# A change to a kernel

A Trainium2 kernel in raw Bass. Each change is traced through the code before it is run; then its result is given, and at the end why.

## The inputs

From the reference program:

~~~python
kernel_name = 'mk_perceiver_d2_seqx_r2_9aad09'
~~~

The reference program's inputs, by name, type and shape:

~~~text
x: float32 [16, 64, 512]
ctx_512: float32 [16, 1601, 256]
L0_xattn_Wq: float32 [512, 512]
L0_xattn_bq: float32 [512]
L0_xattn_Wk: float32 [256, 512]
L0_xattn_bk: float32 [512]
L0_xattn_Wv: float32 [256, 512]
L0_xattn_bv: float32 [512]
L0_xattn_Wo: float32 [512, 512]
L0_xattn_bo: float32 [512]
L0_attn_W_logA: float32 [16, 1, 32]
L0_attn_b_logA: float32 [16, 1]
L0_attn_W_XBC: float32 [16, 160, 32]
L0_attn_b_XBC: float32 [16, 160]
L0_attn_W_gate: float32 [16, 32, 32]
L0_attn_b_gate: float32 [16, 32]
L0_attn_W_out: float32 [512, 512]
L0_attn_b_out: float32 [512]
L0_ffn_router_w: float32 [16, 512]
L0_ffn_router_b: float32 [16]
L0_ffn_w1: float32 [2048, 512]
L0_ffn_b1: float32 [2048]
L0_ffn_w2: float32 [512, 2048]
L0_ffn_b2: float32 [512]
L1_xattn_Wq: float32 [512, 512]
L1_xattn_bq: float32 [512]
L1_xattn_Wk: float32 [256, 512]
L1_xattn_bk: float32 [512]
L1_xattn_Wv: float32 [256, 512]
L1_xattn_bv: float32 [512]
L1_attn_Wq: float32 [512, 64]
L1_attn_Wk: float32 [512, 64]
L1_attn_Wv: float32 [512, 512]
L1_ffn_w_gate: float32 [1536, 512]
L1_ffn_w_up: float32 [1536, 512]
L1_ffn_w_down: float32 [512, 1536]
~~~

## The kernel

This version passes the check below. Parts that the changes do not touch are left out, as marked.

~~~python
from contextlib import ExitStack
import numpy as np
import concourse.bass as bass
from concourse import mybir
F32 = mybir.dt.float32
BF16 = mybir.dt.bfloat16
ALU = mybir.AluOpType
ACT = mybir.ActivationFunctionType
AX = mybir.AxisListType.X
P = 128
B, L, D = 16, 64, 512
TOK = B * L
# ... lines 13 to 15 left out
KC = CD // P
H, DH = 16, D // 16
NPAIR = H // 2
KTILES = [(n, min(P, NK - n)) for n in range(0, NK, P)]
CHUNKS = [(n, min(512, NK - n)) for n in range(0, NK, 512)]
NTG = 4
TGROUPS = [KTILES[4 * j:4 * j + 4] for j in range(NTG)]
QW = 401
QUARTERS = [(0, QW)] + [(QW + (QW - 1) * c, QW - 1) for c in range(3)]
NKP = 4 * QW
PTILES = [(n, min(P, NKP - n)) for n in range(0, NKP, P)]
PGROUPS = [PTILES[4 * j:4 * j + 4] for j in range(NTG)]
NROW = 4
ROWS = P // NROW
WKW = (2 * NROW - 1) * ROWS
# ... lines 31 to 37 left out
class Kit:
    def __init__(self, nc, d, out):
# ... lines 40 to 43 left out
        self.queries = nc.dram_tensor("q_rows", (B, P // 4, 4 * 2 * KD * L), BF16, kind="Internal").ap()
# ... lines 45 to 50 left out
    def sem(self, ctx, name):
        self.used.append(self.nc.alloc_semaphore(name=name))
# ... lines 53 to 82 left out
        before = NT if self.loaded else 0
# ... lines 84 to 131 left out
def constants(k, ident, tri, low):
    nc = k.nc
    with ExitStack() as ctx:
# ... lines 135 to 138 left out
        def _(pool):
            pool.memset(ident[:], 0.0).then_inc(s_set, 1)
            pool.memset(tri[:], 1.0).then_inc(s_set, 1)
            pool.memset(low[:], 0.0).then_inc(s_set, 1)
# ... lines 143 to 148 left out
            pool.affine_select(out=tri[:, L:P], in_=tri[:, L:P], compare_op=ALU.is_ge, fill=0.0, base=-L,
                               pattern=[[0, P - L]], channel_multiplier=1).then_inc(s_done, 1)
            pool.affine_select(out=low[:], in_=low[:], compare_op=ALU.is_ge, fill=FAR, base=0,
                               pattern=[[-1, P]], channel_multiplier=1).then_inc(s_done, 1)
            pool.wait_ge(s_done, 4)
            pool.affine_select(out=low[:, 0:L], in_=low[:, 0:L], compare_op=ALU.is_ge, fill=FAR, base=L - 1,
                               pattern=[[0, L]], channel_multiplier=-1).then_inc(s_done, 1)
            pool.wait_ge(s_done, 5)
def cross0_queries(k, ident, qT, wk, wv, bk):
    nc, d = k.nc, k.d
    with ExitStack() as ctx:
        x = k.sb(ctx, "q0_x", [P, NT, D])
        xT = k.sb(ctx, "q0_xT", [P, KD, TOK])
        wq = k.sb(ctx, "q0_wq", [P, KD, D])
        bq = k.sb(ctx, "q0_bq", [P, KD])
        qf = k.sb(ctx, "q0_qf", [P, 2, 512])
        wkf = k.sb(ctx, "q0_wkf", [P, KC, KD * WKW])
        wvf = k.sb(ctx, "q0_wvf", [P, KC, D])
        banks = [k.ps(ctx, f"q0_bank{n}", [P, 512]) for n in range(4)]
        s_x = k.sem(ctx, "q0_x_in")
        s_x2 = k.sem(ctx, "q0_x_in2")
        s_w = k.sem(ctx, "q0_w_in")
        s_wkv = k.sem(ctx, "q0_wkv_in")
        s_split = k.sem(ctx, "q0_split")
        s_q = k.sem(ctx, "q0_q_done")
        s_qf = k.sem(ctx, "q0_qf_done")
        s_hi = k.sem(ctx, "q0_hi_done")
        s_lo = k.sem(ctx, "q0_lo_done")
        norm = Norm(k, ctx, "q0", x, ident, banks[0:2], xT,
                    lambda t: (s_x, 16) if t < NT // 2 else (s_x2, 16))
        block = ctx.enter_context(nc.Block())
        xv = d["x"].rearrange("(t p) n -> p t n", p=P)
        groups = [(m, c) for m in range(KD) for c in range(TOK // 512)]
        @block.sync
        def _(sp):
            sp.dma_start(x[:, 0:NT // 2, :], xv[:, 0:NT // 2, :]).then_inc(s_x, 16)
            sp.dma_start(x[:, NT // 2:NT, :], xv[:, NT // 2:NT, :]).then_inc(s_x2, 16)
            sp.dma_start(wq[:], d["L0_xattn_Wq"].rearrange("(j p) n -> p j n", p=P)).then_inc(s_w, 16)
            sp.dma_start(bq[:], d["L0_xattn_bq"]).then_inc(s_w, 16)
            sp.dma_start(wkf[:], d["L0_xattn_Wk"].rearrange("(j p) n -> p j n", p=P)).then_inc(s_wkv, 16)
            sp.dma_start(wvf[:], d["L0_xattn_Wv"].rearrange("(j p) n -> p j n", p=P)).then_inc(s_wkv, 16)
            sp.dma_start(bk[:], d["L0_xattn_bk"]).then_inc(s_wkv, 16)
            sp.wait_ge(s_wkv, 48)
        @block.vector
        def _(dve):
            norm.on_vector(dve)
            dve.wait_ge(s_wkv, 48)
            for w, f in ((wk, wkf), (wv, wvf)):
                dve.tensor_copy(w[:, 0], f[:]).then_inc(s_split, 1)
            dve.wait_ge(s_split, 2)
            for w, f in ((wk, wkf), (wv, wvf)):
                dve.tensor_tensor(w[:, 1], f[:], w[:, 0], ALU.subtract).then_inc(s_split, 1)
            for n, (m, c) in enumerate(groups):
                dve.wait_ge(s_q, n + 1)
                dve.tensor_scalar(qf[:, n % 2, :], banks[2 + n % 2][:], bq[:, m:m + 1], float(DH) ** -0.5,
                                  ALU.add, ALU.mult).then_inc(s_qf, 1)
                half = qT[:, 8 * c:8 * c + 8, :, m, :]
                src = qf[:, n % 2, :].rearrange("p (b q) -> p b q", q=L)
                dve.wait_ge(s_qf, n + 1)
                dve.tensor_copy(half[:, :, 0, :], src).then_inc(s_hi, 1)
                dve.wait_ge(s_hi, n + 1)
                dve.tensor_tensor(half[:, :, 1, :], src, half[:, :, 0, :], ALU.subtract).then_inc(s_lo, 1)
        @block.scalar
        def _(act):
            norm.on_scalar(nc, act)
        @block.tensor
        def _(pe):
            norm.on_tensor(pe)
            pe.wait_ge(s_w, 32)
            pe.wait_ge(norm.s_xT, NT)
            for n, (m, c) in enumerate(groups):
                if n >= 2:
                    pe.wait_ge(s_qf, n - 1)
                for j in range(KD):
                    last = pe.matmul(banks[2 + n % 2][:], wq[:, j, m * P:(m + 1) * P],
                                     xT[:, j, 512 * c:512 * c + 512], start=(j == 0), stop=(j == KD - 1))
                last.then_inc(s_q, 1)
PROJ = []
for _kind, _n in (("K", 0), ("K", 1), ("V", 0), ("K", 2), ("V", 1), ("K", 3), ("V", 2), ("V", 3)):
    if _kind == "K":
        PROJ += [("K", _n, m) for m in range(KD)]
    else:
        PROJ += [("V", (min(P * t + P, NKP) - 1) // QW, t) for t in ((0, 1, 2), (3, 4, 5), (6, 7, 8), (9, 10, 11, 12))[_n]]
NPROJ = len(PROJ)
CUTS = [0, 4, 8, 11, 15, 18, 22, 25, NPROJ]
# ... lines 234 to 239 stand in the diff
LAST_USE = [max(n for n in range(NPROJ) if (PROJ[n][1] == c if PROJ[n][0] == "K" else P * PROJ[n][2] < QW * (c + 1)))
            for c in range(4)]
# ... lines 242 to 250 stand in the diff
    return slots
# ... lines 252 to 263 stand in the diff
            g += 1
            groups += 1
def ring_number(b, n):
    return n if b == 0 else next(g for p in range(NPAIR) for e, g, _ in ring_events(b - 1, p) if e == ("proj", n))
def cross0_batches(k, ident, qT, wk, wv, bk, catT, bvT, wo):
    nc, d = k.nc, k.d
    with ExitStack() as ctx:
        stage = k.sb(ctx, "x0_stage", [P, 2, KC, QW])
        chi = k.sb(ctx, "x0_ctx_hi", [P, KC, NKP], BF16)
        clo = k.sb(ctx, "x0_ctx_lo", [P, KC, NKP], BF16)
        qp = k.sb(ctx, "x0_q_rows", [P, 2, 4, 2, KD, L], BF16)
        kT = k.sb(ctx, "x0_kT", [P, 2, 2, KD, NKP], BF16)
        v = k.sb(ctx, "x0_v", [P, 2, 2, NPT, D], BF16)
        prob = k.sb(ctx, "x0_prob", [P, 2, NKP])
        pT = k.sb(ctx, "x0_pT", [P, 2, 2, NPT, P], BF16)
        spare = k.x[:].rearrange("p t n -> p (t n)")
        ph = spare[:, 0:2 * NKT].bitcast(BF16).rearrange("p (u h n) -> p u h n", u=2, h=2)
        nmax = k.sb(ctx, "x0_negmax", [P, 2])
        rsum = k.sb(ctx, "x0_rowsum", [P, 4])
        rinv = k.sb(ctx, "x0_rowinv", [P, 4])
        o = spare[:, 2 * NKT:2 * NKT + 2 * NPAIR * DH].rearrange("p (u a d) -> p u a d", u=2, a=NPAIR)
        zero = k.sb(ctx, "x0_zero", [P, KC])
        score = k.ps(ctx, "x0_score", [P, 2048])
        scores = score[:].rearrange("p (c n) -> p c n", c=4)[:, :, 0:QW]
        ring = [k.ps(ctx, f"x0_ring{n}", [P, 512]) for n in range(RING)]
        pv = k.ps(ctx, "x0_pv", [P, 512])
        ctx_in = [k.sem(ctx, f"x0_ctx_in{n}") for n in range(2)]
        spilled = k.sem(ctx, "x0_q_spilled")
        qp_in = [k.sem(ctx, f"x0_qp_in{n}") for n in range(2)]
        set_done = k.sem(ctx, "x0_set")
        set_pad = k.sem(ctx, "x0_pad_set")
        set_ph = k.sem(ctx, "x0_prob_pad_set")
        chi_done = k.sem(ctx, "x0_chi_done")
        clo_done = k.sem(ctx, "x0_clo_done")
        ring_full = k.sem(ctx, "x0_ring_full")
        hi_done = k.sem(ctx, "x0_hi_done")
        ring_free = k.sem(ctx, "x0_ring_free")
        s_done = k.sem(ctx, "x0_scores_done")
        max_done = k.sem(ctx, "x0_max_done")
        exp_done = k.sem(ctx, "x0_exp_done")
        ph_done = k.sem(ctx, "x0_prob_high_done")
        pl_done = k.sem(ctx, "x0_prob_low_done")
        th_in = [k.sem(ctx, f"x0_turned_high_in{n}") for n in range(2)]
        tl_in = [k.sem(ctx, f"x0_turned_low_in{n}") for n in range(2)]
        pv_done = k.sem(ctx, "x0_pv_done")
        inv_done = k.sem(ctx, "x0_inv_done")
        o_done = k.sem(ctx, "x0_o_done")
        wo_in = k.sem(ctx, "x0_wo_in")
        s_cat = k.sem(ctx, "x0_cat_done")
        block = ctx.enter_context(nc.Block())
        ctxT = d["ctxT"].rearrange("b (j p) n -> p b j n", p=P)
        PAIRS = NPAIR * B
        @block.sync
        def _(sp):
            def load_chunk(b, c, ready):
                if b >= B:
                    return
                if ready is not None:
                    sp.wait_ge(clo_done, ready)
                n0, n = QUARTERS[c]
                sp.dma_start(stage[:, c % 2, :, 0:n], ctxT[:, b, :, n0:n0 + n]).then_inc(ctx_in[c % 2], 16)
            def load_queries(b, free):
                if b >= B:
                    return
                if free is not None:
                    sp.wait_ge(s_done, free)
                for r in range(4):
                    sp.dma_start(qp[32 * r:32 * r + 32, b % 2].rearrange("p a h m q -> p (a h m q)"),
                                 k.queries[b]).then_inc(qp_in[b % 2], 16)
            load_chunk(0, 0, None)
            load_chunk(0, 1, None)
            for a in range(4):
                sp.dma_start(k.queries[:, :, 512 * a:512 * a + 512].rearrange("b p n -> p b n"),
                             qT[32 * a:32 * a + 32].rearrange("p b h m q -> p b (h m q)")).then_inc(spilled, 16)
            load_chunk(0, 2, 1)
            load_chunk(0, 3, 2)
            sp.wait_ge(spilled, 64)
            load_queries(0, None)
            load_queries(1, None)
            load_chunk(1, 0, 3)
# ... lines 344 to 347 left out
            for b in range(B):
                for p in range(NPAIR):
                    g = NPAIR * b + p
                    u = g % 2
                    sp.wait_ge(ph_done, g + 1)
                    if g >= 2:
                        sp.wait_ge(pv_done, g - 1)
                    sp.dma_start(pT[:, u, 0], ph[:, u, 0], transpose=True).then_inc(th_in[u], 16)
                    sp.wait_ge(pl_done, g + 1)
                    sp.dma_start(pT[:, u, 1], ph[:, u, 1], transpose=True).then_inc(tl_in[u], 16)
                    if p == 1:
                        load_chunk(b + 2, 0, 4 * b + 7)
                    if p == 2 and b:
                        load_queries(b + 1, NPAIR * b)
# ... lines 362 to 369 left out
        def _(pool):
            pool.memset(chi[:, :, QW - 1:NKP], 0.0).then_inc(set_done, 1)
            pool.memset(clo[:, :, QW - 1:NKP], 0.0).then_inc(set_done, 1)
            pool.memset(zero[:], 0.0).then_inc(set_done, 1)
            pool.wait_ge(set_done, 3)
            def high_part(b, c, ready):
                n = QUARTERS[c][1]
                pool.wait_ge(ctx_in[c % 2], 16 * (2 * b + (c // 2 + 1)))
                pool.wait_ge(ring_full, ready)
                pool.tensor_tensor(chi[:, :, QW * c:QW * c + n], stage[:, c % 2, :, 0:n],
                                   zero[:].unsqueeze(2).broadcast_to([P, KC, n]), ALU.add).then_inc(chi_done, 1)
            def low_part(b, c):
                n = QUARTERS[c][1]
                at = slice(QW * c, QW * c + n)
                pool.wait_ge(chi_done, 4 * b + c + 1)
                pool.tensor_tensor(clo[:, :, at], stage[:, c % 2, :, 0:n], chi[:, :, at],
                                   ALU.subtract).then_inc(clo_done, 1)
            for c in range(4):
                low_part(0, c)
            pool.wait_ge(spilled, 64)
            for u in range(2):
                for h in range(2):
                    pool.memset(ph[:, u, h, NKP:NKT], 0.0).then_inc(set_ph, 1)
            for c in range(2):
                high_part(1, c, ring_number(0, LAST_USE[c]) + 1)
                low_part(1, c)
            splits = {0: [("high", 1, 2)], 1: [("low", 1, 2)], 2: [("high", 1, 3)], 3: [("low", 1, 3)],
                      5: [("high", 2, 0)], 6: [("low", 2, 0)], 7: [("high", 2, 1), ("low", 2, 1)]}
            for b in range(B):
                for p in range(NPAIR):
                    g = NPAIR * b + p
                    for part, ahead, c in splits.get(p, ()):
                        if b + ahead < B:
                            if part == "high":
                                high_part(b + ahead, c, ring_number(b + ahead - 1, LAST_USE[c]) + 1)
                            else:
                                low_part(b + ahead, c)
                    pool.wait_ge(ph_done, g + 1)
                    if g >= 2:
                        pool.wait_ge(tl_in[g % 2], 16 * (g // 2))
                    pool.tensor_tensor(ph[:, g % 2, 1, 0:NKP], prob[:, g % 2, :], ph[:, g % 2, 0, 0:NKP],
                                       ALU.subtract).then_inc(pl_done, 1)
        @block.tensor
        def _(pe):
            def wait_bank(g):
                if g >= RING:
                    pe.wait_ge(ring_free, g - RING + 1)
            def project(n, b_next, g):
                kind, c, m = PROJ[n]
                if all(PROJ[i][1] < c for i in range(n)):
                    pe.wait_ge(clo_done, 4 * b_next + c + 1)
                wait_bank(g)
                bank = ring[g % RING]
                steps = [(hl_w, src, j) for hl_w, src in ((0, chi), (1, chi), (0, clo)) for j in range(KC)]
                for i, (hl_w, src, j) in enumerate(steps):
                    if kind == "K":
                        w0 = WKW * m + ROWS * (-turned(c) % NROW)
                        n0, w = QW * c, QUARTERS[c][1]
                        out_, lhs, rhs = bank[:, 0:w], wk[:, hl_w, j, w0:w0 + P], src[:, j, n0:n0 + w]
                    else:
                        k0, kw = PTILES[m]
                        out_, lhs, rhs = bank[0:kw, :], src[:, j, k0:k0 + kw], wv[:, hl_w, j, :]
                    last = pe.matmul(out_, lhs, rhs, start=(i == 0), stop=(i == len(steps) - 1))
                last.then_inc(ring_full, 1)
            def scores_of(b, p):
                par = b % 2
                if p == 0:
                    pe.wait_ge(qp_in[par], 64 * (b // 2 + 1))
                    pe.wait_ge(ring_free, ring_number(b, LAST_KEYS) + 1)
                    if b == 0:
                        pe.wait_ge(set_pad, 3)
                if b or p:
                    pe.wait_ge(exp_done, NPAIR * b + p)
                for i, (hq, hk) in enumerate(((0, 0), (1, 0), (0, 1))):
                    for c, (n0, w) in enumerate(QUARTERS):
                        for u in range(2):
                            a = 2 * (p % 2) + u
                            rows = slice(ROWS * ((a + turned(c)) % NROW), ROWS * ((a + turned(c)) % NROW) + ROWS)
                            last = pe.matmul(score[L * u:L * u + L, 512 * c:512 * c + w],
                                             qp[rows, par, a, hq, p // 2, :],
# ... lines 450 to 471 stand in the diff
                for h in range(2):
                    last = pe.transpose(ring[g % RING][:, P * h:P * h + P],
                                        o[:, b % 2, 4 * h:4 * h + 4, :].rearrange("p a d -> p (a d)"), ident[:])
                last.then_inc(ring_full, 1)
            for n in range(NPROJ):
                project(n, 0, n)
            for b, plan in enumerate(PLANS):
                for p in range(len(plan)):
                    if b < B:
                        scores_of(b, p)
# ... lines 482 to 489 stand in the diff
        def _(act):
            def project_hi(n, par, g):
                kind, c, m = PROJ[n]
                act.wait_ge(ring_full, g + 1)
                if kind == "K":
                    n0, w = QW * c, QUARTERS[c][1]
                    nc.scalar.activation(kT[:, par, 0, m, n0:n0 + w], ring[g % RING][:, 0:w], ACT.Identity,
                                         bias=bk[:, KD * turned(c) + m:KD * turned(c) + m + 1]).then_inc(hi_done, 1)
                else:
                    kw = PTILES[m][1]
                    nc.scalar.copy(v[0:kw, par, 0, m, :], ring[g % RING][0:kw, :]).then_inc(hi_done, 1)
            def scaled(g):
                pp, opar = g % NPAIR, g // NPAIR % 2
                act.wait_ge(inv_done, g + 1)
                act.wait_ge(pv_done, g + 1)
                nc.scalar.activation(o[0:L, opar, pp, :], pv[0:L, 0:DH], ACT.Copy, scale=rinv[0:L, g % 4:g % 4 + 1])
                nc.scalar.activation(o[L:P, opar, pp, :], pv[L:P, DH:2 * DH], ACT.Copy,
                                     scale=rinv[L:P, g % 4:g % 4 + 1]).then_inc(o_done, 1)
            def exps(g):
                act.wait_ge(max_done, g + 1)
                if g >= 2:
                    act.wait_ge(pl_done, g - 1)
                nc.scalar.activation(prob[:, g % 2, :].rearrange("p (c n) -> p c n", n=QW), scores, ACT.Exp,
                                     bias=nmax[:, g % 2:g % 2 + 1],
                                     accum_out=rsum[:, g % 4:g % 4 + 1]).then_inc(exp_done, 1)
            def high(g):
                act.wait_ge(exp_done, g + 1)
                if g >= 2:
                    act.wait_ge(th_in[g % 2], 16 * (g // 2))
                elif g == 0:
                    act.wait_ge(set_ph, 4)
                nc.scalar.copy(ph[:, g % 2, 0, 0:NKP], prob[:, g % 2, :]).then_inc(ph_done, 1)
            for n in range(NPROJ):
                project_hi(n, 0, n)
            for b, plan in enumerate(PLANS):
                for p in range(len(plan)):
                    pair = NPAIR * b + p
                    if 3 <= pair:
                        scaled(pair - 3)
                    todo = [exps, high] if b < B else []
                    seen = 0
                    for e, g, vector in ring_events(b, p):
                        if g is None:
                            continue
                        if seen == EXP_AFTER and todo:
                            todo.pop(0)(pair)
                        elif seen == EXP_AFTER + 2 and todo:
                            todo.pop(0)(pair)
                        seen += 1
                        if vector or e[0] == "out":
                            continue
                        act.wait_ge(hi_done, g)
                        project_hi(e[1], 1 - b % 2, g)
                    for do in todo:
                        do(pair)
        @block.vector
        def _(dve):
            def split_chunk(b, c):
                n = QUARTERS[c][1]
                dve.wait_ge(ctx_in[c % 2], 16 * (2 * b + (c // 2 + 1)))
                dve.tensor_copy(chi[:, :, QW * c:QW * c + n], stage[:, c % 2, :, 0:n]).then_inc(chi_done, 1)
            def project_hi(n, par, g):
                kind, c, m = PROJ[n]
                dve.wait_ge(ring_full, g + 1)
                if kind == "K":
                    n0, w = QW * c, QUARTERS[c][1]
                    dve.tensor_scalar(kT[:, par, 0, m, n0:n0 + w], ring[g % RING][:, 0:w],
                                      bk[:, KD * turned(c) + m:KD * turned(c) + m + 1], None, ALU.add).then_inc(hi_done, 1)
                else:
                    kw = PTILES[m][1]
                    dve.tensor_copy(v[0:kw, par, 0, m, :], ring[g % RING][0:kw, :]).then_inc(hi_done, 1)
            def project_lo(n, par, g):
                kind, c, m = PROJ[n]
                dve.wait_ge(hi_done, g + 1)
                if kind == "K":
                    n0, w = QW * c, QUARTERS[c][1]
                    dve.scalar_tensor_tensor(
                        kT[:, par, 1, m, n0:n0 + w], ring[g % RING][:, 0:w],
                        bk[:, KD * turned(c) + m:KD * turned(c) + m + 1],
                        kT[:, par, 0, m, n0:n0 + w], ALU.add, ALU.subtract).then_inc(ring_free, 1)
                else:
                    kw = PTILES[m][1]
                    dve.tensor_tensor(v[0:kw, par, 1, m, :], ring[g % RING][0:kw, :], v[0:kw, par, 0, m, :],
                                      ALU.subtract).then_inc(ring_free, 1)
            def inverse(g):
                dve.wait_ge(exp_done, g + 1)
                if g >= 4:
                    dve.wait_ge(o_done, g - 3)
                dve.reciprocal(rinv[:, g % 4:g % 4 + 1], rsum[:, g % 4:g % 4 + 1]).then_inc(inv_done, 1)
            for c in range(1, 4):
                dve.memset(score[:, 512 * c + QW - 1:512 * c + QW], FAR).then_inc(set_pad, 1)
            dve.wait_ge(set_pad, 3)
            dve.wait_ge(set_done, 3)
            split_chunk(0, 0)
            split_chunk(0, 1)
            for n in range(NPROJ):
                if n in (4, 11):
                    split_chunk(0, 2 if n == 4 else 3)
                project_lo(n, 0, n)
            for b, plan in enumerate(PLANS):
                for p in range(len(plan)):
                    pair = NPAIR * b + p
                    if b < B:
# ... lines 593 to 595 left out
                    for e, g, vector in ring_events(b, p):
                        if e[0] == "proj":
# ... lines 598 to 600 left out
                        elif e[0] == "out":
                            dve.wait_ge(ring_full, g + 1)
                            tok = slice(L * e[1], L * e[1] + L)
                            for n in range(4):
                                dve.tensor_scalar(catT[:, n // 2, n % 2, tok], ring[g % RING][:, L * n:L * n + L],
                                                  bvT[:, n:n + 1], None, ALU.add).then_inc((hi_done, s_cat, s_cat, ring_free)[n], 1)
                    if b < B:
# ... lines 608 to 646 left out
def state_space(k, ident, tri, x):
    nc, d = k.nc, k.d
    with ExitStack() as ctx:
        xT = k.sb(ctx, "m_xT", [P, KD, TOK])
        wB = k.sb(ctx, "m_wB", [P, NPAIR, 2 * NS])
        wC = k.sb(ctx, "m_wC", [P, NPAIR, 2 * NS])
# ... lines 653 to 656 left out
        bB = k.sb(ctx, "m_bB", [P, NPAIR])
        bC = k.sb(ctx, "m_bC", [P, NPAIR])
# ... lines 659 to 664 left out
        bT = k.sb(ctx, "m_bT", [P, NPAIR, TOK])
        cT = k.sb(ctx, "m_cT", [P, NPAIR, TOK])
# ... lines 667 to 710 left out
        projections = [(w, dst, pr, c) for w, dst in ((0, bT), (1, cT)) for pr in range(NPAIR) for c in range(2)]
# ... lines 712 to 743 left out
        def _(pe):
# ... lines 745 to 753 left out
            for n, (w, dst, pr, c) in enumerate(projections):
# ... lines 755 to 782 left out
            def products(n):
                t, g = units[n]
                pe.wait_ge(s_mix, n + 1)
                if n == 0:
                    pe.wait_ge(s_xn, NT)
                if n >= 2:
                    pe.wait_ge(s_yg, n - 1)
                for a in range(4):
                    last = pe.matmul(banks[6 + n % 2][32 * a:32 * a + 32, 0:P],
                                     xn[:, t, P * g + 32 * a:P * g + 32 * a + 32], mix[:, n % 2, a, :],
                                     start=True, stop=True)
                last.then_inc(s_y, 1)
            for n, (t, g) in enumerate(units):
# ... lines 796 to 805 left out
                if n >= 2:
                    products(n - 2)
# ... lines 808 to 813 left out
            products(len(units) - 2)
            products(len(units) - 1)
# ... lines 816 to 824 left out
        def _(act):
# ... lines 826 to 829 left out
            for n, (w, dst, pr, c) in enumerate(projections):
# ... lines 831 to 836 left out
            for n in range(len(units)):
# ... lines 838 to 840 left out
                nc.scalar.activation(dec[:, n % 2], banks[n % 2][:].rearrange("p (a i) -> p a i", a=4), ACT.Exp,
                                     scale=-1.0).then_inc(s_dec, 1)
        @block.vector
        def _(dve):
# ... lines 845 to 894 left out
            for n, (t, g) in enumerate(units):
# ... lines 896 to 905 left out
class Split:
# ... lines 907 to 916 left out
    def on_sync(self, sp):
        for n, (src, _, _) in enumerate(self.pieces):
# ... lines 919 to 925 left out
    def low_on_gpsimd(self, pool):
        for n, (_, hi, lo) in enumerate(self.pieces):
# ... lines 928 to 932 left out
def block_ffn(k, ident, x):
    nc, d = k.nc, k.d
    F = NB * BW
    with ExitStack() as ctx:
# ... lines 937 to 994 left out
        def _(pool):
# ... lines 996 to 1003 left out
            for n, (blk, c) in enumerate(groups):
# ... lines 1005 to 1012 left out
        def _(pe):
# ... lines 1014 to 1021 left out
            def hidden(n):
# ... lines 1023 to 1025 left out
                for i, (hw, hx) in enumerate(TERMS):
# ... lines 1027 to 1058 left out
            for t in range(NT):
                if t >= 2:
                    pe.wait_ge(s_out, t - 1)
                for i, (hh, hw) in enumerate(TERMS):
# ... lines 1063 to 1070 left out
        def _(act):
            def high(n):
# ... lines 1073 to 1081 left out
            for n, (blk, c) in enumerate(groups):
# ... lines 1083 to 1087 left out
                if n >= 1:
                    high(n - 1)
                for i in dq.turns(n - 1):
                    dq.high_on_scalar(act, i)
            high(len(groups) - 1)
# ... lines 1093 to 1096 left out
        def _(dve):
# ... lines 1098 to 1137 left out
            for n, (blk, c) in enumerate(groups):
# ... lines 1139 to 1171 left out
def cross1_queries(k, ident, x, qk, cq, cT, cT_in, cn, cn_in):
    nc, d = k.nc, k.d
    with ExitStack() as ctx:
# ... lines 1175 to 1210 left out
        def _(pe):
# ... lines 1212 to 1214 left out
            for n, (m, c) in enumerate(groups):
# ... lines 1216 to 1227 left out
            for n, (m, c) in enumerate(kgroups):
# ... lines 1229 to 1238 left out
        def _(dve):
# ... lines 1240 to 1243 left out
            for n, (m, c) in enumerate(groups):
# ... lines 1245 to 1250 left out
            for n, (m, c) in enumerate(kgroups):
# ... lines 1252 to 1254 left out
def cross1_batches(k, ident, x, qk, cq, cT, cT_in, cn, cn_in):
    nc, d = k.nc, k.d
    with ExitStack() as ctx:
# ... lines 1258 to 1260 left out
        pT = k.sb(ctx, "y_pT", [P, NTG, 512])
# ... lines 1262 to 1265 left out
        rinv = k.sb(ctx, "y_rinv", [P, 1])
        score = k.ps(ctx, "y_score", [P, 2048])
        tb = [k.ps(ctx, f"y_turn{n}", [P, 512]) for n in range(2)]
        pv = k.ps(ctx, "y_pv", [P, 512])
# ... lines 1270 to 1319 left out
        def _(pe):
            def tile(u, par, scores, products):
                if scores:
# ... lines 1323 to 1328 left out
                    if products:
                        pe.wait_ge(s_e, u)
                    for c, (n0, w) in enumerate(CHUNKS):
                        for s in range(2):
                            for j in range(KC):
                                last = pe.matmul(score[L * s:L * s + L, 512 * c:512 * c + w],
                                                 queries[:, j, L * s:L * s + L], cT[:, par, s, j, n0:n0 + w],
                                                 start=(j == 0), stop=(j == KC - 1))
                    last.then_inc(s_s, 1)
                if products:
# ... lines 1339 to 1343 left out
                    def turn(j):
# ... lines 1345 to 1347 left out
                        for i, (k0, kw) in enumerate(TGROUPS[j]):
                            last = pe.transpose(tb[t][0:kw, P * i:P * i + P], prob[:, other, k0:k0 + kw], ident[:])
                        last.then_inc(s_t, 1)
                    def product(j):
                        pe.wait_ge(s_tf, 5 * (u - 1) + j + 1)
                        for i, (k0, kw) in enumerate(TGROUPS[j]):
                            for s in range(2):
                                last = pe.matmul(pv[L * s:L * s + L, 0:CD], pT[0:kw, j, P * i + L * s:P * i + L * s + L],
                                                 cn[0:kw, other, s, 4 * j + i, :],
# ... lines 1357 to 1381 left out
        def _(act):
            def tile(u, par, scores, products):
                other = 1 - par
                def turned_back(j):
                    t = (other + j) % 2
                    n, kw = P * len(TGROUPS[j]), TGROUPS[j][0][1]
                    act.wait_ge(s_t, 5 * (u - 1) + j + 1)
                    nc.scalar.copy(pT[0:kw, j, 0:n], tb[t][0:kw, 0:n]).then_inc(s_tf, 1)
                if products:
# ... lines 1391 to 1396 left out
                if products:
# ... lines 1398 to 1403 left out
        def _(dve):
            def tile(u, par, scores, products):
# ... lines 1406 to 1416 left out
                if products:
                    other = 1 - par
                    dve.wait_ge(s_e, u)
                    dve.reciprocal(rinv[:], stat[:, other, 3:4]).then_inc(s_inv, 1)
                    dve.wait_ge(s_inv, u)
                    dve.wait_ge(s_pv, u)
                    dve.tensor_scalar(o[:], pv[:, 0:CD], rinv[:], None, ALU.mult).then_inc(s_o, 1)
# ... lines 1424 to 1431 left out
DQ = 64
def self1(k, ident, low, x, wug, wd, w_in):
    nc, d = k.nc, k.d
    with ExitStack() as ctx:
# ... lines 1436 to 1442 left out
        pT = k.sb(ctx, "s_pT", [P, NT, P])
# ... lines 1444 to 1463 left out
        def _(sp):
            for n, w in enumerate(("L1_attn_Wq", "L1_attn_Wk")):
# ... lines 1466 to 1472 left out
        def _(pe):
# ... lines 1474 to 1505 left out
            for t in range(NT):
# ... lines 1507 to 1509 left out
                pe.matmul(banks[2 + t % 4][:], pT[:, t, :], v[:, t, :], start=True, stop=True).then_inc(s_o, 1)
        @block.scalar
        def _(act):
# ... lines 1513 to 1517 left out
            for t in range(NT):
                nc.scalar.activation(prob[:, t, :], sc[:, t, :], ACT.Exp, bias=stat[:, 1, t:t + 1],
                                     scale=float(DQ) ** -0.5, accum_out=stat[:, 2, t:t + 1]).then_inc(s_e, 1)
        @block.vector
        def _(dve):
# ... lines 1523 to 1527 left out
            for t in range(NT):
                dve.tensor_tensor(sc[:, t, :], banks[6 + t // 4][:, P * (t % 4):P * (t % 4) + P], low[:],
# ... lines 1530 to 1534 left out
            for n in range(2):
                dve.wait_ge(s_t, n + 1)
                dve.tensor_copy(pT[:, 4 * n:4 * n + 4, :],
# ... lines 1538 to 1550 left out
class Dequant:
# ... lines 1552 to 1555 left out
    def __init__(self, k, ctx, stage, free, bank, ident):
        self.k, self.nc, self.bank, self.ident, self.free = k, k.nc, bank, ident, free
        self.w = stage[:].rearrange("p a n -> p (a n)").rearrange("p (s n) -> p s n", n=512)
        self.scale = k.sb(ctx, "w_scale", [P, self.SLOTS, 2, 512 // QB])
# ... lines 1560 to 1568 left out
        for n, name in enumerate(self.MATRICES):
            src = k.d[name].rearrange("(o p) c -> p o c", p=P)
            for a in range(MF):
                j, og = (a // (MF // 4), a % (MF // 4)) if n < 2 else (a, 0)
                c0 = (j * NF if n < 2 else 512 * j) + 512 * og
                self.pieces.append((src[:, 4 * og:4 * og + 4, P * j:P * j + P], k.scratch[name][:, :, c0:c0 + 512]))
# ... lines 1575 to 1599 left out
    def front_on_vector(self, dve, i):
        w = self.w[:, i % self.SLOTS, :]
        blocks = w.rearrange("p (b n) -> p b n", n=QB)
        s, inv = self.scale[:, i % self.SLOTS, 0], self.scale[:, i % self.SLOTS, 1]
# ... lines 1604 to 1618 left out
    def multiply_on_gpsimd(self, pool, i):
        blocks = self.w[:, i % self.SLOTS, :].rearrange("p (b n) -> p b n", n=QB)
        pool.wait_ge(self.s_unit, 6 * i + 6)
        pool.tensor_tensor(blocks, blocks, self.scale[:, i % self.SLOTS, 0].unsqueeze(2).broadcast_to([P, 512 // QB, QB]),
# ... lines 1623 to 1639 left out
def quant_ffn(k, ident, x, wug, wd, s_w):
    nc, d = k.nc, k.d
    with ExitStack() as ctx:
# ... lines 1643 to 1704 left out
        def _(pool):
# ... lines 1706 to 1718 left out
            for n, m in enumerate(by_gpsimd):
# ... lines 1720 to 1724 left out
        def _(pe):
            norm.on_tensor(pe)
            for n, (w, m, c) in enumerate(groups):
# ... lines 1728 to 1734 left out
                for i, (hw, hx) in enumerate(TERMS):
# ... lines 1736 to 1742 left out
            for m in range(MF):
                pe.wait_ge(s_ol, m + 1)
                for t in range(NT):
                    for i, (hh, hw) in enumerate(TERMS):
# ... lines 1747 to 1751 left out
        def _(act):
# ... lines 1753 to 1756 left out
            for t in range(NT):
                act.wait_ge(norm.s_turned, t + 1)
                nc.scalar.activation(uT[:, :, t * P:(t + 1) * P], banks[t][:].rearrange("p (j n) -> p j n", j=KD),
                                     ACT.Identity, bias=big[:], scale=unit[:, 0, 1:2]).then_inc(norm.s_xT, 1)
# ... lines 1761 to 1765 left out
            def rounded(dst, src, n, done):
                nc.scalar.activation(dst, src, ACT.Identity, bias=big[:], scale=unit[:, n, 1:2]).then_inc(done, 1)
            for n in range(half):
                hidden(n)
            def chain(c):
# ... lines 1771 to 1780 left out
                if 2 <= c <= MF + 1:
                    i = c - 2
                    act.wait_ge(s_sg, i + 1)
                    nc.scalar.activation(tmp[:, i % NB_T, :], tmp[:, i % NB_T, :], ACT.Identity, bias=big[:],
                                         scale=65536.0).then_inc(s_sr, 1)
# ... lines 1786 to 1792 left out
            for m in range(MF + 1):
# ... lines 1794 to 1799 left out
                if m - 1 in by_gpsimd:
                    act.wait_ge(s_h1, m)
                    nc.scalar.activation(gate[:, m - 1, :], gate[:, m - 1, :], ACT.Identity, bias=unbig[:],
                                         scale=1.0).then_inc(s_whole, 1)
# ... lines 1804 to 1911 left out
def cross0(k, ident, x):
    d = k.d
    with ExitStack() as c0:
        catT = k.sb(c0, "catT", [P, 2, 2, TOK])
        bvT = k.sb(c0, "bvT", [P, 4])
        qT = x[:].rearrange("p t n -> p (t n)").bitcast(BF16).rearrange("p (b h m q) -> p b h m q", b=B, h=2, m=KD)
# ... lines 1918 to 1925 left out
def build(nc, d, out):
    k = Kit(nc, d, out)
    with ExitStack() as ctx:
        ident = k.sb(ctx, "ident", [P, P])
        tri = k.sb(ctx, "tri", [P, P])
        low = k.sb(ctx, "low", [P, P])
        constants(k, ident, tri, low)
# ... lines 1933 to 1943 left out
        self1(k, ident, low, x, wug, wd, w_in)
# ... lines 1945 to 1957 left out
def lay_out(i):
    f = np.ascontiguousarray
    pairs = lambda a: a.reshape((2, 4, 2, DH) + a.shape[1:])
    ctx = i["ctx_512"]
    return {
# ... lines 1963 to 1971 left out
        "L0_attn_WX": f(i["L0_attn_W_XBC"][:, 0:DH].transpose(2, 0, 1)),
        "L0_attn_WB": f(i["L0_attn_W_XBC"][:, DH:DH + NS].transpose(2, 0, 1)),
        "L0_attn_WC": f(i["L0_attn_W_XBC"][:, DH + NS:].transpose(2, 0, 1)),
        "L0_attn_WG": f(i["L0_attn_W_gate"].transpose(2, 0, 1)),
        "L0_attn_WA": f(i["L0_attn_W_logA"][:, 0].T),
        "L0_attn_bX": f(i["L0_attn_b_XBC"][:, 0:DH].reshape(1, D)),
        "L0_attn_bB": columns(i["L0_attn_b_XBC"][:, DH:DH + NS]),
        "L0_attn_bC": columns(i["L0_attn_b_XBC"][:, DH + NS:]),
# ... lines 1980 to 1994 left out
def kernel(**inputs):
# ... lines 1996 to 2004 left out
    return r.results[0]["out"].reshape(B, L, D)
~~~

## The check

Each version is built for the chip and then run in the instruction-level simulator with its race detector on. The run must end, and the outputs must be finite and agree with the reference within bounds. A version can fail by a data race, a semaphore race, a deadlock, NaN or inf, wrong values, a read of memory that it has not written, or a refusal by the build. The simulator fills memory that was never written with NaN and refuses most reads of bytes that still belong to an earlier tile. The race detector takes semaphore waits and drains, with what follows from them, as order. Queue order serves between TensorE's matmuls and transposes, except in the row-tile case below; on another engine it does not order a compute instruction's write after an earlier compute instruction's read, whatever the distance. It also counts as data races, when nothing orders them, two engines on one PSUM bank and 32-partition quadrant, reads included; two matmuls from different row tiles of one tiling mode into one bank and quadrant; and two Pool instructions in which different Q7 cores both read or both write the same 16 partitions, the cores being counted from each operand's start partition. A wait on an engine's compute instruction covers its earlier compute instructions. Most reads of SBUF or PSUM bytes last written under another tensor's name are refused, padding included.

## Change 1, to the kernel above

~~~diff
--- before.py
+++ after.py
@@ -234,6 +234,7 @@
 SLICES = list(zip(CUTS[:-1], CUTS[1:]))
 RING = 3
 EXP_AFTER = 1
+HIGH_AFTER = 1
 NPT = len(PTILES)
 NKT = NPT * P
 LAST_KEYS = max(n for n in range(NPROJ) if PROJ[n][0] == "K")
@@ -242,9 +243,11 @@
 def batch_plan(b):
     slots = []
     for p in range(NPAIR if b < B else 3):
+        due = 2 <= NPAIR * b + p < NPAIR * B + 2
         steps = [("proj", n) for n in range(*SLICES[p])] if b < B - 1 else []
-        if 2 <= NPAIR * b + p < NPAIR * B + 2:
-            steps.append(("pv", NPAIR * b + p - 2))
+        if due:
+            steps.insert(HIGH_AFTER, ("high", NPAIR * b + p - 2))
+            steps.append(("low", NPAIR * b + p - 2))
         if b and p == 2:
             steps.append(("out", b - 1))
         slots.append(steps)
@@ -252,12 +255,12 @@
 PLANS = [batch_plan(b) for b in range(B + 1)]
 RING_BASE = [NPROJ]
 for _plan in PLANS:
-    RING_BASE.append(RING_BASE[-1] + sum(1 for s in _plan for e in s if e[0] != "pv"))
+    RING_BASE.append(RING_BASE[-1] + sum(1 for s in _plan for e in s if e[0] in ("proj", "out")))
 def ring_events(b, p):
-    g = RING_BASE[b] + sum(1 for s in PLANS[b][:p] for e in s if e[0] != "pv")
+    g = RING_BASE[b] + sum(1 for s in PLANS[b][:p] for e in s if e[0] in ("proj", "out"))
     groups = 0
     for e in PLANS[b][p]:
-        if e[0] == "pv":
+        if e[0] in ("high", "low"):
             yield e, None, False
         else:
             yield e, g, groups == EXP_AFTER and b < B
@@ -450,22 +453,23 @@
                                              kT[rows, par, hk, p // 2, QW * c:QW * c + w],
                                              start=(i == 0), stop=(i == 2))
                 last.then_inc(s_done, 1)
-            def products(g):
+            def products(g, hp):
                 pp, u, vpar = g % NPAIR, g % 2, g // NPAIR % 2
-                if pp == 0:
-                    pe.wait_ge(ring_free, RING_BASE[g // NPAIR])
-                if g:
-                    pe.wait_ge(o_done, g)
-                pe.wait_ge(th_in[u], 16 * (g // 2 + 1))
-                for hp in range(2):
-                    if hp:
-                        pe.wait_ge(tl_in[u], 16 * (g // 2 + 1))
-                    for t, (k0, kw) in enumerate(PTILES):
-                        for hv in range(2 - hp):
-                            last = pe.matmul(pv[:, 0:2 * DH], pT[0:kw, u, hp, t, :],
-                                             v[0:kw, vpar, hv, t, 2 * DH * pp:2 * DH * (pp + 1)],
-                                             start=(hp == 0 and t == 0 and hv == 0), stop=(hp == 1 and t == NPT - 1))
-                last.then_inc(pv_done, 1)
+                if hp == 0:
+                    if pp == 0:
+                        pe.wait_ge(ring_free, RING_BASE[g // NPAIR])
+                    if g:
+                        pe.wait_ge(o_done, g)
+                    pe.wait_ge(th_in[u], 16 * (g // 2 + 1))
+                else:
+                    pe.wait_ge(tl_in[u], 16 * (g // 2 + 1))
+                for t, (k0, kw) in enumerate(PTILES):
+                    for hv in range(2 - hp):
+                        last = pe.matmul(pv[:, 0:2 * DH], pT[0:kw, u, hp, t, :],
+                                         v[0:kw, vpar, hv, t, 2 * DH * pp:2 * DH * (pp + 1)],
+                                         start=(hp == 0 and t == 0 and hv == 0), stop=(hp == 1 and t == NPT - 1))
+                if hp:
+                    last.then_inc(pv_done, 1)
             def turned_out(b, g):
                 pe.wait_ge(o_done, NPAIR * (b + 1))
                 wait_bank(g)
@@ -482,8 +486,8 @@
                     for e, g, _ in ring_events(b, p):
                         if e[0] == "proj":
                             project(e[1], b + 1, g)
-                        elif e[0] == "pv":
-                            products(e[1])
+                        elif e[0] in ("high", "low"):
+                            products(e[1], int(e[0] == "low"))
                         else:
                             turned_out(e[1], g)
         @block.scalar
~~~

### Trace

1. The hunks in order.
- `HIGH_AFTER = 1`: a new constant.
- `batch_plan`: the single `("pv", g)` step becomes `("high", g)`, inserted at index 1, and `("low", g)`, appended; g = pair − 2 as before.
- `RING_BASE` and `ring_events`: ring numbers count only "proj" and "out"; "high" and "low" yield `g = None`.
- `products(g, hp)`: split in two. The high half waits on `ring_free`, `o_done`, `th_in`; the low half waits on `tl_in` and increments `pv_done`. It touches the PSUM tile `pv`, `pT` and `v`.
- PE dispatch: "high" calls `products(.., 0)`, "low" calls `products(.., 1)`.

2. Are the ring numbers unchanged? Before, every non-"pv" event was "proj" or "out", so the sums are equal. NPROJ = 16 + 13 = 29. RING_BASE[0] = 29; batch 0 has 29 projections and no "out", so RING_BASE[1] = 58 and RING_BASE[2] = 88. `groups` rises only in the else branch (`g += 1`, `groups += 1`), so the `vector` flag still falls on the second ring event of a slot. `ring_number` matches `("proj", n)` only and is untouched.

3. New PE order in slot P, with ring events G0, G1, …: `scores_of(P)`, proj G0, high(P−2), proj G1, …, low(P−2), then "out" when p == 2 and b > 0. Slices hold 4, 4, 3, 4, 3, 4, 3, 4 projections, so at least two follow the high half. For b = 15 and b = 16 the list is empty; `insert(1, ..)` on an empty list yields [high], then low, which is the old order. b = 16 has pairs 128, 129 due (g = 126, 127) and pair 130 carries only "out".

4. The other engines' loops. ScalarE: `if g is None: continue` stands before `seen` is touched, so both new events are skipped. Its order in slot P remains `scaled(P−3)`, project_hi G0, exps(P), [G1 goes to VectorE], project_hi G2, high(P), project_hi G3. VectorE tests `e[0] == "proj"` and `elif e[0] == "out"`; "high" and "low" match neither. Pool and SP do not iterate the plan. No stream but the PE's changes.

5. Can high(g), now earlier, wait on something that needs a later PE instruction? First `pe.wait_ge(o_done, g)` with g = P−2 needs scaled(0..P−3). `scaled(pair - 3)` is ScalarE's first item of slot P. It waits `inv_done ≥ P−2` and `pv_done ≥ P−2`. The latter comes from low(P−3), issued in PE slot P−1. `inverse(P−3)` waits `exp_done ≥ P−2` and `o_done ≥ P−6`, both older. Its call site is in left-out lines 593–595 or 608 on; that ScalarE item already preceded project_hi G0 in the old order. ScalarE's slot P−1 items need only PE slot P−1 projections and scores. For P = 3: o_done ≥ 1 needs low(0), in slot 2, which is behind the PE. No cycle.

6. `pe.wait_ge(th_in[u], 16 * (g // 2 + 1))`. SP issues that transpose after `ph_done ≥ g+1` and `pv_done ≥ g−1`. ScalarE's high(P−2) sits in its slot P−2, after project_hi G2 of that slot. `pv_done ≥ P−3` needs low(P−4), PE slot P−2. SP must first pass iteration g−1 = P−3: `pl_done ≥ P−2` from Pool, and possibly `load_chunk` with `clo_done`, or `load_queries(b + 1, NPAIR * b)` with an old `s_done` value.

7. The suspicion: does SP or Pool, before iteration g, wait on a `ring_full` value produced after G0 of slot P? Pool's `high_part` waits `ring_number(.., LAST_USE[c]) + 1`. PROJ indices: K0 0–3, K1 4–7, V tiles 0–2 at 8–10, K2 11–14, tiles 3–5 at 15–17, K3 18–21, tiles 6–8 at 22–24, tiles 9–12 at 25–28. LAST_USE: 128t < 401 gives t = 3, n = 15; < 802 gives t = 6, n = 22; < 1203 gives t = 9, n = 25; the last is 28. At Pool iteration p = 5, `("high", 2, 0)` needs projection 15 of batch b+1, made in PE slot (b, 4). At p = 7, `("high", 2, 1)` needs n = 22, slot (b, 6). At p = 0 and 2, `("high", 1, 2)` and `("high", 1, 3)` need projections 25 and 28 of batch b, slot (b−1, 7). Each lies in a slot before the Pool iteration's own number, and Pool iteration g is needed only in PE slot g+2. SP at p == 1 waits `clo_done ≥ 4b+7`: low(b+1, 2), Pool iteration (b, 1), before that iteration's `pl_done`. The further loads in lines 362–369 are left out. On the printed lines this closes.

8. `pe.wait_ge(ring_free, RING_BASE[g // NPAIR])` for pp == 0, slot (b, 2). For b = 1 it needs 58 frees: ring events 0..57, all issued by the end of batch 0's slots. VectorE passed them two slots earlier. This wait also orders the reads of `v[.., vpar, ..]` after `project_lo`; the low half follows on the same queue and inherits it.

9. Semaphore counts. `pv_done` rises once per g, on the last low matmul, 128 times in all. The Trainium skill, "TensorE: Matmul & The Clock Gate", states that matmuls start and end in program order, so that increment covers the high half's reads of `pT[:, u, 0]`. SP's `sp.wait_ge(pv_done, g - 1)` still guards both overwrites of `pT[:, u]`. `th_in[u]` gets its next increment only after `pv_done` of g, which follows the PE wait, so one DMA per semaphore is in flight and the waits stay unambiguous.

10. The open accumulation group. `pv` gets `start=True` on the first high matmul and stays open while projections G1… run with `start=(i == 0)` into `ring[g % RING]`. Do these clear its written-bits? The Trainium skill, "PSUM — Partial Sum Buffer", says the first-matmul flag clears the bank holding the output and only that bank. `score` is 2048 fp32, 4 banks; three ring tiles of 512 fp32 and `pv` of 512 fp32 are 2 KiB each, 8 banks in total, so each ring tile owns a bank other than `pv`'s. No score matmul or transpose falls between the halves, since "out" follows low. The sum has 26 + 13 matmuls in the old order, hence the same value.

11. Bank conflict on `pv`. ScalarE's reads in scaled(g−1) end before `o_done ≥ g`, which high(g) waits for; that increment is on the second activation and covers the first. scaled(g) waits `pv_done ≥ g+1`. Writes of `v`: projections in batch b write parity 1 − b%2, which products(8b−2) and (8b−1) read in slots (b, 0) and (b, 1). V writes start at n = 8, slot (b, 2), after `ring_full` of a later PE matmul. low(8b−1) remains in slot (b, 1), ahead of it.

12. Weighing. Only PE order changed, no moved wait needs a later PE instruction, and no operand or space changes. The riskiest new access is the low half accumulating into `pv` after interleaved `start=True` projections, closed by `pv = k.ps(ctx, "x0_pv", [P, 512])` holding its own bank; the earlier write is closed by `pe.wait_ge(o_done, g)`. The version should pass.

Verdict before the run: it passes the check (chance of passing: 92 in 100).

### Result

The version passed the check. It also gave the right result on a Trainium2 chip.

## Why change 1 passed

A near version failed with a data race:

~~~text
PsumBankConflict: PSUM bank conflict (core 0): Activation READ(x0_pv) and the earlier PE WRITE(x0_pv) both use PSUM bank 7, partitions 0-31, and nothing orders them: the earlier instruction is PE instruction #441 and engine Activation is only synchronized with PE instructions through #415.
Prior Instruction I-2319 :  PE Matmult out=[dt.float32@x0_pv_set+64:[[512, 128], [1, 64]]] in=[dt.bfloat16@x0_v_set+6720:[[26624, 128], [1, 64]], dt.bfloat16@x0_pT_set+3328:[[6656, 128], [1, 128]]] start_tensor_calc=False stop_tensor_calc=False tile_size=(128, 128) tile_position=(0, 0) 
[cut]
~~~

From that version to this one:

~~~diff
--- before.py
+++ after.py
@@ -235,4 +235,5 @@
 RING = 3
 EXP_AFTER = 1
+HIGH_AFTER = 1
 NPT = len(PTILES)
 NKT = NPT * P
@@ -244,8 +245,7 @@
     for p in range(NPAIR if b < B else 3):
         due = 2 <= NPAIR * b + p < NPAIR * B + 2
-        steps = [("high", NPAIR * b + p - 2)] if due else []
-        if b < B - 1:
-            steps += [("proj", n) for n in range(*SLICES[p])]
+        steps = [("proj", n) for n in range(*SLICES[p])] if b < B - 1 else []
         if due:
+            steps.insert(HIGH_AFTER, ("high", NPAIR * b + p - 2))
             steps.append(("low", NPAIR * b + p - 2))
         if b and p == 2:
@@ -459,6 +459,6 @@
                     if pp == 0:
                         pe.wait_ge(ring_free, RING_BASE[g // NPAIR])
-                    if g >= 2:
-                        pe.wait_ge(o_done, g - 1)
+                    if g:
+                        pe.wait_ge(o_done, g)
                     pe.wait_ge(th_in[u], 16 * (g // 2 + 1))
                 else:
@@ -466,5 +466,5 @@
                 for t, (k0, kw) in enumerate(PTILES):
                     for hv in range(2 - hp):
-                        last = pe.matmul(pv[:, 2 * DH * u:2 * DH * u + 2 * DH], pT[0:kw, u, hp, t, :],
+                        last = pe.matmul(pv[:, 0:2 * DH], pT[0:kw, u, hp, t, :],
                                          v[0:kw, vpar, hv, t, 2 * DH * pp:2 * DH * (pp + 1)],
                                          start=(hp == 0 and t == 0 and hv == 0), stop=(hp == 1 and t == NPT - 1))
@@ -505,9 +505,8 @@
             def scaled(g):
                 pp, opar = g % NPAIR, g // NPAIR % 2
-                w0 = 2 * DH * (g % 2)
                 act.wait_ge(inv_done, g + 1)
                 act.wait_ge(pv_done, g + 1)
-                nc.scalar.activation(o[0:L, opar, pp, :], pv[0:L, w0:w0 + DH], ACT.Copy, scale=rinv[0:L, g % 4:g % 4 + 1])
-                nc.scalar.activation(o[L:P, opar, pp, :], pv[L:P, w0 + DH:w0 + 2 * DH], ACT.Copy,
+                nc.scalar.activation(o[0:L, opar, pp, :], pv[0:L, 0:DH], ACT.Copy, scale=rinv[0:L, g % 4:g % 4 + 1])
+                nc.scalar.activation(o[L:P, opar, pp, :], pv[L:P, DH:2 * DH], ACT.Copy,
                                      scale=rinv[L:P, g % 4:g % 4 + 1]).then_inc(o_done, 1)
             def exps(g):
~~~

The exposed place is `pv`, one PSUM bank that TensorE writes in `products` and ScalarE reads in `scaled`. The change moves the first write of group g up to just after the slot's first projection. `pe.wait_ge(o_done, g)` moves with it, so both reads of scaled(g−1) end first; `act.wait_ge(pv_done, g + 1)` holds scaled(g) until the low half ends. The projections between the halves target `ring` banks and leave the written-bits of `pv` alone.

The near version alternated halves, `pv[:, 2 * DH * u:2 * DH * u + 2 * DH]`, and relaxed the wait to `pe.wait_ge(o_done, g - 1)`. With DH = 32 the halves are columns 0–63 and 64–127 of one bank. The message names a PE write at `x0_pv_set+64`, so u = 1, and an unordered Activation read in bank 7, partitions 0-31: `x0_pT_set+3328` is u = 1, hp = 0, t = 0, and `x0_v_set+6720` = 6656 + 64 is vpar = 0, hv = 1, pp = 1. The gap from #415 to #441 is 26, which fits 24 score matmuls and two more after the last low matmul of g = 0. The write is the second matmul of the high half of g = 1, which has no `o_done` wait under `g >= 2`, and the read is scaled(0), whose only direct wait on TensorE is `pv_done` ≥ 1.

The rule comes from the message and from the Trainium skill, "PSUM — Partial Sum Buffer": two engines collide on one bank and quadrant even at disjoint columns. On a chip that race could raise a collision error (not run). This version also ran correctly on the chip.

The trace in hindsight. Step 11 decided it: it closed the bank conflict on `pv` with `o_done ≥ g` before high(g) and `pv_done ≥ g+1` before scaled(g), the very wait that the near version relaxed. One sentence of step 5 is too narrow: ScalarE's slot P−1 items need more than that slot's projections and scores, since `scaled` waits on `pv_done` and `inv_done`, `exps` on `pl_done` and `high` on `th_in`. These are met from earlier slots, so the conclusion of no cycle stands. Step 12 ranked the open accumulation group above that wait as the main risk; the near version's run shows the bank guard was the more fragile place. Step 5 rested on the left-out call site of `inverse`, and step 7 on left-out SP loads; the completed run settles that neither forms a cycle with the earlier high half. The right values, on the chip too, agree with step 10 on the written-bits.

To carry over. When matmuls into a PSUM tile that another engine reads are moved earlier or split, check that the group's first write still waits for the previous group's last read of that bank and quadrant. Alternating column halves inside one bank is not a double buffer and does not allow the wait to be relaxed by one.
